# A change to a kernel

A Trainium2 kernel in raw Bass. Each change is traced through the code before it is run; then its result is given, and at the end why.

## The inputs

The reference program's inputs, by name, type and shape:

~~~text
x: float32 [32, 32, 256]
ctx_1024: float32 [32, 257, 256]
mask_1x1xSxS2_fk1: float32 [1, 1, 32, 257]
L0_xattn_Wq: float32 [256, 256]
L0_xattn_bq: float32 [256]
L0_xattn_Wk: float32 [256, 256]
L0_xattn_bk: float32 [256]
L0_xattn_Wv: float32 [256, 256]
L0_xattn_bv: float32 [256]
L0_xattn_Wo: float32 [256, 256]
L0_xattn_bo: float32 [256]
L0_attn_Wqkv: float32 [256, 768]
L0_attn_conv_w: float32 [256, 16, 4]
L0_attn_conv_b: float32 [256]
L0_attn_null_k: float32 [1, 1, 256]
L0_attn_null_v: float32 [1, 1, 256]
L0_attn_W_out: float32 [256, 256]
L0_attn_b_out: float32 [256]
L0_ffn_router_w: float32 [8, 256]
L0_ffn_w1: float32 [8, 1024, 256]
L0_ffn_b1: float32 [8, 1024]
L0_ffn_w2: float32 [8, 256, 1024]
L0_ffn_b2: float32 [8, 256]
L1_xattn_Wq: float32 [256, 256]
L1_xattn_Wk: float32 [256, 256]
L1_xattn_Wv: float32 [256, 256]
L1_xattn_Wo: float32 [256, 256]
L1_xattn_q_norm_w: float32 [16]
L1_xattn_k_norm_w: float32 [16]
L1_ffn_w_gate: float32 [256, 8]
L1_ffn_w1: float32 [8, 256, 512]
L1_ffn_w3: float32 [8, 256, 512]
L1_ffn_w2: float32 [8, 512, 256]
~~~

## The kernel

This version passes the check below. Parts that the changes do not touch are left out, as marked.

~~~python
from contextlib import ExitStack
import concourse.bass as bass
import numpy as np
from concourse import mybir
F32 = mybir.dt.float32
U32 = mybir.dt.uint32
I32 = mybir.dt.int32
ALU = mybir.AluOpType
ACT = mybir.ActivationFunctionType
AX_X = mybir.AxisListType.X
P = 128
B, T, D = 32, 32, 256
# ... lines 13 to 15 left out
NT = B * T // P
# ... lines 17 to 24 left out
TOPK = 2
EB = 4
NTILE = (TOPK * TOK + E_ * (P - 1)) // P
# ... lines 28 to 101 left out
def perceiver_block(nc, io, out):
    ctx = ExitStack()
    with ctx:
# ... lines 105 to 110 left out
        bank = [lower[:, i, :] for i in range(4)] + [upper[:, i, :] for i in range(4)]
        const = sb("const", [P, NCONST])
        vec = sb("vec", [P, NVEC])
        ident = const[:, C_IDENT:C_IDENT + P]
# ... lines 115 to 171 left out
        scattered = sem("scattered")
# ... lines 173 to 179 left out
        xs = [Signals(sem, f"cross{l}_") for l in range(2)]
        selfs = [Signals(sem, f"self{l}_") for l in range(2)]
# ... lines 182 to 184 left out
        ctxb = [ar.take(KC, QS) for _ in range(2)]
        dctx = [ar.take(KC, QB, LASTKEY) for _ in range(2)]
        ktb = [ar.take(KC, S) for _ in range(2)]
        vb = [ar.take(KW2, D) for _ in range(2)]
        kraw = [[ar.take(KW2, D) for _ in range(QB)] for _ in range(2)]
        ksq = [ar.take(KW2, D) for _ in range(2)]
        kn = [ar.take(KW2, D) for _ in range(2)]
        krope = [ar.take(KW2, D) for _ in range(2)]
# ... lines 193 to 199 left out
        probT = [ar.take(KW2, 4, P) for _ in range(2)]
# ... lines 201 to 203 left out
        xq = [ar.take(KC, QB, 2, T) for _ in range(2)]
        both = ar.take(KC, 2, P)
        joined, second = ar.take(KC, P), ar.take(KC, P)
        prob = [ar.take(4, S) for _ in range(2)]
# ... lines 208 to 218 left out
        KEYS_AHEAD = (2, 8)
        DIFF_AHEAD = (2, 7)
        SUMS_AHEAD, NORM_AHEAD, ROPE_AHEAD, TURN_AHEAD = 7, 3, 3, 2
# ... lines 222 to 233 left out
        mark = sb("mark", [1, 1])
# ... lines 235 to 245 left out
        kbd = [ar.take(KC, 8, KQ) for _ in range(2)]
        sc = [ar.take(2 * HG * HG, KQ) for _ in range(2)]
        scT = [ar.take(2 * HG, P) for _ in range(2)]
        vbd = [ar.take(D) for _ in range(2)]
        av = [ar.take(NH, HD) for _ in range(2)]
        avT = [ar.take(KC, P) for _ in range(2)]
        aft = [ar.take(2 * D) for _ in range(2)]
# ... lines 253 to 256 left out
        gram = [[ar.take(GH, P) for _ in range(2)] for _ in range(4)]
        gout = [ar.take(GH, P) for _ in range(2)]
        mixed = [ar.take(NH, HD) for _ in range(2)]
# ... lines 260 to 263 left out
        ew = [ar.take(max(EW)) for _ in range(EB)]
        eb1 = [ar.take(H0 // P) for _ in range(EB)]
        eh = [ar.take(H0 // P, P) for _ in range(2)]
        esilu = [ar.take(H1) for _ in range(2)]
        exs = [ar.take(D) for _ in range(EB)]
        exT = [ar.take(KC, P) for _ in range(2)]
        eys = [ar.take(D) for _ in range(2)]
        eyg = [[ar.take(D) for _ in range(TOPK)] for _ in range(NT)]
        zero = sb("zero", [P, D])
        onehot = [sb(f"onehot{i}", [P, NT, E_]) for i in range(TOPK)]
# ... lines 274 to 279 left out
        slotf = sb("slotf", [P, TOPK, NT])
        slot = sb("slot", [P, TOPK, NT], U32)
# ... lines 282 to 301 left out
        def _(sp):
# ... lines 303 to 333 left out
            def expert_traffic(l):
                q = ms
                base = l * NTILE
                def weights(m, k):
                    e = sp.value_load(tile_expert[0:1, bass.ds(m, 1)], min_val=0, max_val=E_ - 1)
                    sp.dma_start(ew[k][:, 0:EW[l]], io[f"ew{l}"][:, bass.ds(e * EW[l], EW[l])]).then_inc(q[f"w{k}"], 16)
                    if l == 0:
                        sp.dma_start(eb1[k], io["b1"][:, bass.ds(e * (H0 // P), H0 // P)]).then_inc(q[f"w{k}"], 16)
                def tokens(m, k):
                    sp.dma_start(exs[k], xslot[l][bass.ds(m * P, P), :]).then_inc(q[f"xs{k}"], 16)
                def store(m, k):
                    sp.wait_ge(q["dnc"], base + m + 1)
                    sp.dma_start(yslot[l][bass.ds(m * P, P), :], eys[k % 2]).then_inc(q[f"ys{k % 2}"], 16)
                sp.wait_ge(routed, ROUTED[l]["tiles"])
                weights(0, 0)
                weights(1, 1)
                sp.wait_ge(scattered, 16 * TOPK * NT * (l + 1))
                for k in range(EB):
                    tokens(k, k)
                for k in range(2, EB):
                    weights(k, k)
                def turn_over(m, k, more):
                    if more:
                        sp.wait_ge(q["xst"], base + m + 1)
                        tokens(m + EB, k)
                        sp.wait_ge(q["dnw"], base + m + 1)
                        weights(m + EB, k)
                    store(m, k)
                with sp.Fori(0, ROUNDS - 2) as it:
                    for k in range(EB):
                        turn_over(EB * it + k, k, True)
                for m in range((ROUNDS - 2) * EB, NTILE):
                    turn_over(m, m % EB, m + EB < NTILE)
            cross_loads(0)
            sp.dma_start(rw0[:, :, :], io["rw0"].rearrange("(c p) n -> p c n", p=P)).then_inc(weights_in, 16)
            sp.dma_start(b2sb[:, :], io["b2"]).then_inc(weights_in, 16)
            sp.dma_start(rw1[:, :, :], io["rw1"].rearrange("(c p) n -> p c n", p=P)).then_inc(weights_in, 16)
            sp.wait_ge(blank, 1)
            for l in range(2):
                sp.dma_start(xslot[l].rearrange("(t p) d -> p t d", p=P),
                             zero[:, :].unsqueeze(1).to_broadcast([P, NTILE, D])).then_inc(zeroed, 16)
            expert_traffic(0)
            sp.wait_ge(ms["dnw"], NTILE)
            cross_loads(1)
            expert_traffic(1)
            sp.wait_ge(x_ready, 6)
            sp.dma_start(out.rearrange("(t p) d -> p t d", p=P), x[:, :, :]).then_inc(out_stored, 16)
            sp.wait_ge(out_stored, 16)
        def after(eng, sem, value):
            if not isinstance(value, int) or value > 0:
                eng.wait_ge(sem, value)
        def slots(eng, slot, first, last=None):
            for s in range(first, 0 if last is None else last):
                slot(s // QB, s // QB % 2, s % QB, None)
            if last is not None:
                return
            for k in range(2):
                for j in range(QB):
                    slot(k, k, j, None)
            with eng.Fori(1, NT // 2 - 1) as it:
                for k in range(2):
                    for j in range(QB):
                        slot(2 * it + k, k, j, it)
            for k in range(2):
                for j in range(QB):
                    slot(NT - 2 + k, k, j, None)
        def quads(eng, body):
            for k in range(2):
                body(k, k, True)
            with eng.Fori(1, NT // 2 - 1) as it:
                for k in range(2):
                    body(2 * it + k, k, True)
            for k in range(2):
                body(NT - 2 + k, k, k == 0)
        def tiles(eng, body):
            for k in range(EB):
                body(k, k, 0, 2)
            with eng.Fori(1, ROUNDS - 1) as it:
                for k in range(EB):
                    body(EB * it + k, k, it, 2)
            for k in range(LAST):
                body(NTILE - LAST + k, k, ROUNDS - 1, min(2, LAST - 1 - k))
# ... lines 416 to 424 stand in the diff
                        for c in range(KC):
                            ins = nc.tensor.transpose(bank[b][:, (2 * t + c) * P:(2 * t + c + 1) * P],
                                                      xn[:, 2 * b + t, c * P:c * P + P], ident)
                    ins.then_inc(ln_turned, 1)
            def cross(l, early=False):
                q = xs[l]
                def last_values():
                    pe.wait_ge(lastkeys_loaded, 16 * KC)
                    for m in range(KC):
                        for c in range(KC):
                            ins = mm(bank[6][:, m * B:m * B + B], wkv[l][:, c, D + m * P:D + m * P + P], ctxl[:, c, :],
                                     start=(c == 0), stop=(c == KC - 1))
                    ins.then_inc(q["lvw"], 1)
                def last_keys():
                    for c in range(KC):
                        ins = mm(bank[7][0:B, 0:D], ctxl[:, c, :], wkv[l][:, c, 0:D], start=(c == 0), stop=(c == KC - 1))
                    ins.then_inc(q["lastkeys"], 1)
                def turn_last_keys():
                    pe.wait_ge(q["lastkeys"], 5)
                    for c in range(KC):
                        ins = nc.tensor.transpose(bank[5][:, c * B:c * B + B], lraw[0:B, c * P:c * P + P], ident[0:B, 0:B])
                    ins.then_inc(q["lastkeys"], 1)
                def emptied_before(n, k, j, w, kind):
                    b = batch(n, j)
                    n2, _, j2, _ = ahead(n, k, j, 0, TURN_AHEAD)
                    n3, _, j3, _ = ahead(n, k, j, 0, KEYS_AHEAD[l])
                    if kind == "values" and there(n3):
                        pe.wait_ge(q["kc"], KW2 * batch(n3, j3) + w + 1)
                    elif kind != "turned" and l == 1 and there(n2):
                        pe.wait_ge(q["tc"], KW2 * batch(n2, j2) + w + 1)
                    elif not isinstance(b, int) or b >= 0:
                        after(pe, q["vc"], KW2 * b + w + 1)
                    else:
                        after(pe, q["kc"], KW2 * (batch(n3, j3) - 1) + w + 1)
                def keys(n, k, j, it, w):
                    n2, k2, j2, pair = ahead(n, k, j, it, KEYS_AHEAD[l])
                    if not there(n2):
                        return
                    emptied_before(n, k, j, w, "keys")
                    if w == 0:
                        pe.wait_ge(q[f"ctx{k2}"], 16 * (pair + 1))
                    for c in range(KC):
                        if l == 0:
                            o, a, v = bank[6 + w][:, 0:S], wkv[l][:, c, w * P:w * P + P], ctxb[k2][:, c, j2 * S:j2 * S + S]
                        else:
                            o, a, v = bank[6 + w][:, 0:D], ctxb[k2][:, c, j2 * S + w * P:j2 * S + w * P + P], wkv[l][:, c, 0:D]
                        ins = mm(o, a, v, start=(c == 0), stop=(c == KC - 1))
                    ins.then_inc(q["kw"], 1)
                def turn_keys(n, k, j, it, w):
                    n2, k2, j2, pair = ahead(n, k, j, it, TURN_AHEAD)
                    if not there(n2):
                        return
                    emptied_before(n, k, j, w, "turned")
                    pe.wait_ge(q["krope"], batch(n2, j2) + 1)
                    for c in range(KC):
                        ins = nc.tensor.transpose(bank[6 + w][:, c * P:c * P + P], krope[j2 % 2][:, w, c * P:c * P + P], ident)
                    ins.then_inc(q["tw"], 1)
                def values(n, k, j, it, w):
                    n2, k2, j2, pair = ahead(n, k, j, it, 1)
                    if not there(n2):
                        return
                    emptied_before(n, k, j, w, "values")
                    if l == 1 and isinstance(n, int) and n == 1 and j < 2:
                        if j == 0 and w == 0:
                            pe.wait_ge(q["qrope"], 2)
                        for c in range(KC):
                            nc.tensor.transpose(bank[6 + w][:, D + c * P:D + c * P + P],
                                                xn[:, 4 + 2 * j + w, c * P:c * P + P], ident)
                    pe.wait_ge(q["dc"], batch(n2, j2) + 1)
                    for c in range(KC):
                        ins = mm(bank[6 + w][:, 0:D], dctx[k2][:, c, j2, w * P:w * P + P], wkv[l][:, c, D:2 * D],
                                 start=(c == 0), stop=(c == KC - 1))
                    ins.then_inc(q["vw"], 1)
                def scores(n, k, j, it):
                    n2, k2, j2, pair = ahead(n, k, j, it, 1)
                    if not there(n2):
                        return
                    b2 = batch(n2, j2)
                    if l == 0:
                        pe.wait_ge(q["kc"], KW2 * b2 + KW2)
# ... lines 505 to 511 left out
                    for i in range(4):
                        rows = slice(32 * i, 32 * i + 32)
                        for c in range(KC):
                            ins = mm(bank[i][64 * c:64 * c + 64, 0:S],
# ... lines 516 to 518 left out
                def turns(n, k, j, it, w):
# ... lines 520 to 525 left out
                    for i in range(4):
                        ins = nc.tensor.transpose(bank[4][:, i * P:i * P + P], prob[j % 2][:, i, w * P:w * P + P], ident)
                    ins.then_inc(q["turnw"], 1)
                def weigh(n, k, j, it):
# ... lines 530 to 538 left out
                    for c in range(KC):
                        for w in range(KW2):
                            for i in range(4):
                                mm(bank[5][32 * i:32 * i + 32, 64 * c:64 * c + 64],
                                   vb[j % 2][:, w, c * P + 32 * i:c * P + 32 * i + 32], probT[j % 2][:, w, i, 64 * c:64 * c + 64],
                                   start=(w == 0), stop=(w == KW2 - 1))
                    for i in range(4):
                        ins = mm(bank[5][32 * i:32 * i + 32, P:2 * P], rcp[j % 2][:, i:i + 1].to_broadcast([P, 32]), ident,
# ... lines 547 to 552 left out
                def output(n, k):
# ... lines 554 to 556 left out
                    for c in range(KC):
                        ins = mm(bank[5][:, 0:D], joined[:, c, :], wo[l][:, c, :], start=(c == 0), stop=(c == KC - 1))
# ... lines 559 to 586 left out
                if l == 0:
                    pe.wait_ge(wx_loaded[l], 48)
                    for i in range(4):
# ... lines 590 to 592 left out
                        for c in range(KC):
                            ins = mm(bank[4 + i % 2][:, :], wq[0][:, c, m * P:m * P + P], xnT[:, c, h * 512:h * 512 + 512],
# ... lines 595 to 600 left out
                elif early:
# ... lines 602 to 608 left out
                else:
                    for t in range(NT):
                        pe.wait_ge(ln_copied, 4 * 3 + t // 2 + 1)
                        after(pe, q["qc"], t - 1)
                        for c in range(KC):
                            ins = mm(bank[4 + t % 2][:, 0:D], xnT[:, c, t * P:t * P + P], wq[1][:, c, :],
# ... lines 615 to 620 left out
                    for b in range(2):
                        for t in range(2):
                            for c in range(KC):
                                ins = nc.tensor.transpose(bank[b][:, (2 * t + c) * P:(2 * t + c + 1) * P],
                                                          xn[:, 2 * b + t, c * P:c * P + P], ident)
# ... lines 626 to 630 left out
            def fold_output():
# ... lines 632 to 634 left out
                for o in range(KC):
                    for i in range(KC):
                        ins = nc.tensor.transpose(bank[4][:, o * D + i * P:o * D + i * P + P], wout[:, i, o * P:o * P + P], ident)
                ins.then_inc(q["wow"], 1)
                for o in range(KC):
                    ins = mm(bank[7][:, 0:D], vec[:, V_BO + o:V_BO + o + 1].to_broadcast([P, P]),
# ... lines 641 to 643 left out
                for i in range(KC):
                    for o in range(KC):
                        ins = mm(bank[5 + i][:, :], woT[:, o, i * P:i * P + P],
                                 const[:, C_CS + o * 2 * D:C_CS + (o + 1) * 2 * D], start=(o == 0), stop=(o == KC - 1))
                    ins.then_inc(q["wfw"], 1)
            def self_short():
                q = selfs[0]
                def project(i):
                    m, h = ITEMS[i]
                    after(pe, q["prc"], i - 1)
                    for c in range(KC):
                        ins = mm(bank[4 + i % 2][:, :], wqkv[:, c, m * P:m * P + P], xnT[:, c, h * 512:h * 512 + 512],
                                 start=(c == 0), stop=(c == KC - 1))
                    ins.then_inc(q["prw"], 1)
                def compress(kind, c):
                    for f in range(CF):
                        ins = mm(bank[(6, 0)[kind] + c][:, 0:B * (NKEY - 1)], bdw[:, c * CF + f, :],
                                 (kT, vT)[kind][:, c, f:TOK:CF], start=(f == 0), stop=(f == CF - 1))
                    ins.then_inc(q["cvw"], 1)
                def values(n):
                    after(pe, q["vbd"], n)
                    after(pe, q["normed"], n - 1)
                    for c in range(KC):
                        ins = nc.tensor.transpose(bank[0][0:KG, c * P:c * P + P], vcT[:, c, n, :, :].rearrange("p r k -> p (r k)"),
                                                  ident)
                    ins.then_inc(q["vrw"], 1)
                def scores(n):
                    pe.wait_ge(q["kbd"], KC * (n + 1))
                    after(pe, q["masked"], n)
                    for c in range(KC):
                        ins = mm(bank[4 + c][:, 0:8 * KQ], qT[:, c, n * P:n * P + P],
                                 kbd[n % 2][:, c, :, :].rearrange("p h k -> p (h k)"), start=True, stop=True)
                    ins.then_inc(q["sw"], 1)
                def turns(n):
# ... lines 678 to 680 left out
                    for a in range(2 * HG):
                        ins = nc.tensor.transpose(upper[0:KG, 2 + a // 4, (a % 4) * P:(a % 4) * P + P],
                                                  flat[:, KG * a:KG * a + KG], ident)
                    ins.then_inc(q["ptw"], 1)
                def weigh(n):
                    pe.wait_ge(q["ptc"], n + 1)
                    pe.wait_ge(q["vbd"], min(n + 2, NT))
                    for a in range(2 * HG):
                        at, end = HG * HD * a, min(HG * HD * (a + 1), D)
                        ins = mm(bank[0][:, D + at:D + end], scT[n % 2][0:KG, a, :], vbd[n % 2][0:KG, at:end],
                                 start=True, stop=True)
                    ins.then_inc(q["pvw"], 1)
                def turn_back(n):
# ... lines 694 to 696 left out
                    for c in range(KC):
                        ins = nc.tensor.transpose(bank[1][:, c * P:c * P + P], flat[:, c * P:c * P + P], ident)
                    ins.then_inc(q["avw"], 1)
                def along_channels(n):
                    pe.wait_ge(q["avc"], n + 1)
                    after(pe, q["ac"], n)
                    for c in range(KC):
                        ins = mm(bank[2][:, :], avT[n % 2][:, c, :], wf[:, c, :], start=(c == 0), stop=(c == KC - 1))
                    ins.then_inc(q["aw"], 1)
                def along_tokens(n):
                    pe.wait_ge(q["ac"], n + 1)
                    after(pe, q["yc"], n)
                    for c in range(2):
                        ins = mm(bank[3][:, 0:D], const[:, C_BD + c * P:C_BD + c * P + P], aft[n % 2][:, c * D:c * D + D],
# ... lines 711 to 723 left out
                pe.wait_ge(q["prc"], 8)
                for c in range(KC):
                    compress(1, c)
                pe.wait_ge(q["prc"], 12)
                scores(0)
                pe.wait_ge(q["cvc"], 4)
                pe.wait_ge(q["null"], 4)
                values(0)
                for n in range(NT):
                    turns(n)
                    if n:
                        turn_back(n - 1)
                    if n + 1 < NT:
                        scores(n + 1)
                        values(n + 1)
                    if n:
                        along_channels(n - 1)
                    weigh(n)
                    if n:
                        along_tokens(n - 1)
                turn_back(NT - 1)
                along_channels(NT - 1)
                along_tokens(NT - 1)
            def self_gram():
                q = selfs[1]
                def turn(t):
                    if t >= NT:
                        return
                    pe.wait_ge(ln_norm, 4 * NT + t + 1)
                    if t == 0:
                        pe.wait_ge(q["pads"], 1)
                    after(pe, q["turnc" if t % 2 == 0 else "turnd"], t // 2)
                    for r in range(GH):
                        ins = nc.tensor.transpose(bank[t % 2][:, r * P:r * P + P],
                                                  xpad[:, t, 4 * r:4 * r + 4, :].rearrange("p h d -> p (h d)"), ident)
                    ins.then_inc(q["turnw"], 1)
                def products(n):
                    if n >= NT:
                        return
                    pe.wait_ge(q["turnc" if n % 2 == 0 else "turnd"], n // 2 + 1)
                    after(pe, q["exp"], 4 * n)
                    for r in range(GH):
                        for g in range(4):
                            v = xpadT[PAD * g:PAD * g + PAD, r, n * P:n * P + P]
                            ins = mm(upper[:, g, r * P:r * P + P], v, v, start=True, stop=True)
                    ins.then_inc(q["sw"], 1)
                def weigh(n):
                    pe.wait_ge(q["keptv"], 2 * n + 2)
                    pe.wait_ge(q["keptg"], 2 * n + 2)
                    after(pe, q["outc"], n)
                    for r in range(GH):
                        for g in range(4):
                            ins = mm(bank[2][PAD * g:PAD * g + PAD, r * P:r * P + P], xpad[:, n, 4 * r + g, :],
                                     gram[g][n % 2][:, r, :], start=True, stop=True)
                    ins.then_inc(q["pvw"], 1)
                def turn_back(n):
                    pe.wait_ge(q["outc"], n + 1)
                    after(pe, q["normed"], n)
                    for r in range(GH):
                        ins = nc.tensor.transpose(bank[3][:, r * P:r * P + P], gout[n % 2][:, r, :], ident)
                    ins.then_inc(q["backw"], 1)
                turn(0)
                turn(1)
                products(0)
                for n in range(NT):
                    turn(n + 2)
                    products(n + 1)
                    if n:
                        turn_back(n - 1)
                    weigh(n)
                turn_back(NT - 1)
            def experts(l, s):
                q = ms
                base = l * NTILE
                nh = HC[l]
                rw = (rw0, rw1)[l]
                pe.wait_ge(ln_copied, 4 * (TURNS[s] + 1))
                pe.wait_ge(weights_in, 48)
                for t in range(NT):
                    for c in range(KC):
# ... lines 804 to 809 stand in the diff
                    .then_inc(ranked, 1)
                if l == 0:
                    pe.wait_ge(routed, ROUTED[l]["gate"])
                    for t in range(NT):
                        ins = nc.tensor.transpose(bank[4 + t // 4][0:E_, (t % 4) * P:(t % 4) * P + P], gate[:, t, :], ident)
                    ins.then_inc(ranked, 1)
                    pe.wait_ge(q["cwtc"], 2)
                    for t in range(NT):
                        after(pe, q["cwbc"], t - 1)
                        mm(bank[4 + t % 2][:, 0:D], gateT[:, t * P:t * P + P], b2sb[:, :], start=True, stop=True)\
                            .then_inc(q["cwb"], 1)
                    pe.wait_ge(q["cwbc"], NT)
                def turn(m, k, it):
                    pe.wait_ge(q[f"xs{k}"], 16 * (l * OF[k] + it + 1))
                    after(pe, q["xsc"], base + m)
                    for c in range(KC):
                        ins = nc.tensor.transpose(bank[0][:, c * P:c * P + P], exs[k][:, c * P:c * P + P], ident)
                    ins.then_inc(q["xst"], 1)
                def hidden(m, k, it):
                    pe.wait_ge(q["xsc"], base + m + 1)
                    pe.wait_ge(q[f"w{k}"], (32 if l == 0 else 16) * (2 * l * OF[k] + it + 1))
                    for half in range(2):
                        if l == 0:
                            after(pe, q["upc"], 2 * m + half - 1)
                        else:
                            after(pe, q["silu" if half == 0 else "upc"], (0 if half == 0 else 2 * base) + m)
                        for i in range(4):
                            for c in range(KC):
                                at = c * H0 + (4 * half + i) * P if l == 0 else half * KC * H1 + c * H1 + i * P
                                ins = mm(bank[1 + half][:, i * P:i * P + P], ew[k][:, at:at + P], exT[k % 2][:, c, :],
                                         start=(c == 0), stop=(c == KC - 1))
                        ins.then_inc(q["upw"], 1)
                def lower(m, k):
                    pe.wait_ge(q["upc"], 2 * base + (2 if l == 0 else 1) * (m + 1))
                    after(pe, q["dnc"], base + m - 1)
                    for i in range(nh):
                        at = EW[l] - nh * D + i * D
                        ins = mm(bank[4 + k % 2][:, 0:D], eh[k % 2][:, i, :], ew[k][:, at:at + D], start=(i == 0), stop=(i == nh - 1))
                    ins.then_inc(q["dnw"], 1)
                def ahead(by, m, k, it):
                    return m + by, (k + by) % EB, it + (k + by) // EB
                def body(m, k, it, more=2):
                    if more > 0:
                        hidden(*ahead(1, m, k, it))
# ... lines 854 to 859 stand in the diff
                tiles(pe, body)
            turn_xn(0)
            cross(0)
            fold_output()
            turn_xn(1)
            self_short()
            turn_xn(2)
            experts(0, 2)
            cross(1, early=True)
            turn_xn(3)
            cross(1)
            self_gram()
            turn_xn(5)
            experts(1, 5)
        @block.scalar
        def _(act):
            copy = ACT.Copy
            A = nc.scalar.activation
            def ln_root(s):
                act.wait_ge(ln_var, s + 1)
                A(ln_sd[:, :], ln_ve[:, :], ACT.Sqrt).then_inc(ln_std, 1)
            def ln_copy(s):
                for b in range(4):
                    act.wait_ge(ln_turned, 4 * TURNS[s] + b + 1)
                    A(xnT[:, :, 256 * b:256 * b + 256].rearrange("p c (t q) -> p t c q", t=2),
                      bank[b][:, :].rearrange("p (t c q) -> p t c q", t=2, c=KC), copy).then_inc(ln_copied, 1)
            def cross(l, early=False):
                q = xs[l]
                def last_values():
                    act.wait_ge(q["lvw"], 1)
                    for m in range(KC):
                        raw = bank[6][:, m * B:m * B + B]
                        if l == 0:
                            ins = A(vlast[l][:, m, :], raw, ACT.Identity, bias=vec[:, V_BV + m:V_BV + m + 1])
                        else:
                            ins = A(vlast[l][:, m, :], raw, copy)
                    ins.then_inc(q["lvc"], 1)
                def keys(n, k, j, it, w):
                    n2, k2, j2, pair = ahead(n, k, j, it, KEYS_AHEAD[l])
                    if not there(n2):
                        return
                    b2 = batch(n2, j2)
                    act.wait_ge(q["kw"], KW2 * b2 + w + 1)
                    if l == 1:
                        after(act, q["kn"], b2 - 2 * QB + 1)
                        A(kraw[k2][j2][:, w, :], bank[6 + w][:, 0:D], copy).then_inc(q["kc"], 1)
                        return
                    after(act, q["scores"], b2 - 1)
                    A(ktb[j2 % 2][:, w, :], bank[6 + w][:, 0:S], ACT.Identity, bias=vec[:, V_BK + w:V_BK + w + 1])\
                        .then_inc(q["kc"], 1)
                def squares(n, k, j, it):
                    n2, k2, j2, pair = ahead(n, k, j, it, SUMS_AHEAD)
                    if l == 0 or not there(n2):
                        return
                    b2 = batch(n2, j2)
                    act.wait_ge(q["kc"], KW2 * b2 + KW2)
                    after(act, q["ss"], b2 - 1)
                    A(ksq[j2 % 2], kraw[k2][j2], ACT.Square).then_inc(q["sq"], 1)
                def turned_keys(n, k, j, it, w):
                    n2, k2, j2, pair = ahead(n, k, j, it, TURN_AHEAD)
                    if l == 0 or not there(n2):
                        return
                    b2 = batch(n2, j2)
                    act.wait_ge(q["tw"], KW2 * b2 + w + 1)
                    after(act, q["scores"], b2 - 1)
                    A(ktb[j2 % 2][:, :, w * P:w * P + P], bank[6 + w][:, 0:D].rearrange("p (c r) -> p c r", c=KC), copy)\
                        .then_inc(q["tc"], 1)
                def values(n, k, j, it, w):
                    n2, k2, j2, pair = ahead(n, k, j, it, 1)
                    if not there(n2):
                        return
                    b2 = batch(n2, j2)
                    act.wait_ge(q["vw"], KW2 * b2 + w + 1)
                    if l == 1 and isinstance(n, int) and n == 1 and j < 2:
                        t = 4 + 2 * j + w
                        A(qT[:, :, t * P:t * P + P], bank[6 + w][:, D:2 * D].rearrange("p (c q) -> p c q", c=KC), copy)\
                            .then_inc(q["qtc"], 1)
                    after(act, q["pvw"], b2 - 1)
                    A(vb[j2 % 2][:, w, :], bank[6 + w][:, 0:D], copy).then_inc(q["vc"], 1)
                def exps(n, k, j, it, half):
# ... lines 940 to 996 left out
                elif early:
# ... lines 998 to 1137 left out
        def _(dve):
# ... lines 1139 to 1165 left out
            def cross(l, early=False):
# ... lines 1167 to 1275 left out
                def queries(half, step):
# ... lines 1277 to 1287 left out
                    elif step == 2:
# ... lines 1289 to 1297 left out
                def second_slot(n, k, j, it):
                    n0, k0, j0, _ = ahead(n, k, j, it, -1)
# ... lines 1300 to 1314 left out
                def slot(n, k, j, it):
# ... lines 1316 to 1318 left out
                    n0, k0, j0, _ = ahead(n, k, j, it, -1)
# ... lines 1320 to 1336 left out
                elif early:
# ... lines 1338 to 1443 left out
            def experts(l, s):
# ... lines 1445 to 1482 left out
                for i in range(TOPK):
# ... lines 1484 to 1506 left out
                for i in range(TOPK):
# ... lines 1508 to 1546 left out
                for t in range(NT):
                    dve.wait_ge(gathered[t // (NT // 2)], 16 * TOPK * (NT // 2) * (l + 1))
                    for i in range(TOPK):
# ... lines 1550 to 1565 left out
        def _(pool):
            G = nc.gpsimd
            own = Tally(pool_own)
            def cross(l):
                q = xs[l]
                def rope(dst, src, r, first, m, sem_name, base):
# ... lines 1572 to 1575 left out
                    G.tensor_tensor(turned[:, :, :, 0:8], of[:, :, :, 8:16], bc(HD, HD + 8), ALU.mult).then_inc(q["turned"], 1)
                    G.tensor_tensor(turned[:, :, :, 8:16], of[:, :, :, 0:8], bc(HD + 8, 2 * HD), ALU.mult).then_inc(q["turned"], 1)
                    G.tensor_tensor(straight, of, bc(0, HD), ALU.mult).then_inc(q["turned"], 1)
                    pool.wait_ge(q["turned"], 3 * base + 3)
                    G.tensor_tensor(dst, ka[0:r, 0:m, :], kb[0:r, 0:m, :], ALU.add).then_inc(q[sem_name], 1)
# ... lines 1581 to 1589 left out
                def last_column(n, k, j, it):
# ... lines 1591 to 1595 left out
                    G.tensor_copy(ktb[j2 % 2][:, :, LASTKEY:S], klast[:, :, bass.ds(b2, 1)]).then_inc(q["kl"], 1)
                def differ(n, k, j, it):
# ... lines 1598 to 1604 left out
                    G.tensor_tensor(dctx[k2][:, :, j2, :], of[:, :, 0:LASTKEY],
                                    of[:, :, LASTKEY:S].to_broadcast([P, KC, LASTKEY]), ALU.subtract).then_inc(q["dc"], 1)
                def spread(n, k, c):
                    after(pool, q["scores"], QB * (n - 1))
                    G.tensor_tensor(xq[k][:, c, :, :, :],
# ... lines 1610 to 1613 left out
                def slot(n, k, j, it):
                    if l == 1:
                        last_column(n, k, j, it)
                        if isinstance(n, int) and n == 1 and j == QB - 1:
                            pool.wait_ge(q["qtc"], 6)
                    differ(n, k, j, it)
                    if there(n) and there(n + 1) and j < KC:
                        spread(n + 1, k ^ 1, j)
                    rotate(n, k, j, it)
                if l == 0:
                    pool.wait_ge(const_loaded, 32)
                    slots(pool, slot, -KEYS_AHEAD[l], 0)
                    pool.wait_ge(q["qc"], 4)
                else:
                    pool.wait_ge(normw_loaded, 16)
                    for base, m_, dst in ((C_RQ, 1, 0), (C_RK, KW2 + 1, 32)):
                        which = 0 if base == C_RQ else 1
                        tab = const[:, base:base + 32 * m_].rearrange("p (m k) -> p m k", k=32)
                        o = ropew[:, dst:dst + 32 * m_].rearrange("p (m k) -> p m k", k=32)
                        for a, b, wa in ((0, 16, 0), (16, 24, 8), (24, 32, 0)):
                            wv = normw[:, which, wa:wa + b - a].unsqueeze(1).to_broadcast([P, m_, b - a])
                            ins = G.tensor_tensor(o[:, :, a:b], tab[:, :, a:b], wv, ALU.mult)
                            own.inc(ins)
                    pool.wait_ge(pool_own, own.n)
                    G.memset(mark[:, :], 0.0).then_inc(q["rw"], 1)
                    pool.wait_ge(q["lastkeys"], 4)
                    rope(lraw[0:B, :].unsqueeze(1), lsq[0:B, :].unsqueeze(1), B, KW2, 1, "lastkeys", 0)
                    pool.wait_ge(q["lastkeys"], 5)
                    slots(pool, slot, -KEYS_AHEAD[l], -TURN_AHEAD)
                    differ(-1, 1, QB - 2, None)
                    rotate(-1, 1, QB - 2, None)
                    pool.wait_ge(q["lastkeys"], 7)
                    last_column(-1, 1, QB - 2, None)
                    pool.wait_ge(q["qtc"], 2)
                for c in range(KC):
                    spread(0, 0, c)
                if l == 1:
                    slots(pool, slot, -1, 0)
                slots(pool, slot, 0)
            def self_short():
                q = selfs[0]
                pool.wait_ge(x_ready, 1)
                for v in sc:
                    own.inc(G.memset(v[:, NH:, :], 0.0))
                pool.wait_ge(pool_own, own.n)
                G.memset(mark[:, :], 0.0).then_inc(blanked, 1)
                pool.wait_ge(wa_loaded, 48)
                G.tensor_tensor(bdw.rearrange("p a (h o) -> p a h o", o=HD),
                                cw[:, :, :].unsqueeze(2).to_broadcast([P, KC * CF, 8, HD]),
                                const[:, C_HM1:C_HM1 + 8].unsqueeze(1).unsqueeze(3).to_broadcast([P, KC * CF, 8, HD]),
                                ALU.mult).then_inc(q["bdw"], 1)
                pool.wait_ge(q["cvc"], 2)
                pool.wait_ge(q["null"], 2)
                for n in range(NT):
                    after(pool, q["sw"], n - 1)
                    for c in range(KC):
                        mine = kcT[:, c, QB * n:QB * n + QB, :].rearrange("p b k -> p (b k)")
                        G.tensor_tensor(kbd[n % 2][:, c, :, :], mine.unsqueeze(1).to_broadcast([P, 8, KQ]),
                                        const[:, C_HM16:C_HM16 + 8].unsqueeze(2).to_broadcast([P, 8, KQ]), ALU.mult)\
                            .then_inc(q["kbd"], 1)
            def self_gram():
                q = selfs[1]
                pool.wait_ge(x_ready, 4)
                own.inc(G.memset(xpad[:, :, :, HD:HD + 1], 1.0))
                own.inc(G.memset(xpad[:, :, :, HD + 1:PAD], 0.0))
                pool.wait_ge(pool_own, own.n)
                G.memset(mark[:, :], 0.0).then_inc(q["pads"], 1)
                for n in range(NT):
                    for g in (1, 3):
                        pool.wait_ge(q["exp"], 4 * n + g + 1)
                        v = gram[g][n % 2]
                        G.tensor_tensor(v, v, keep.unsqueeze(1).to_broadcast([P, GH, P]), ALU.mult).then_inc(q["keptg"], 1)
            def experts(l, s):
                q = ms
                base = l * NTILE
                pool.wait_ge(zeroed, 32)
                pool.wait_ge(routed, ROUTED[l]["slots"])
                pool.wait_ge(ln_norm, NT * (s + 1))
                at = lambda i, t: bass.IndirectOffsetOnAxis(ap=slot[:, i, t:t + 1], axis=0)
                for t in range(NT):
                    for i in range(TOPK):
                        G.indirect_dma_start(out=xslot[l], out_offset=at(i, t), in_=xn[:, t, :], in_offset=None)\
                            .then_inc(scattered, 16)
                for k in range(2):
                    pool.wait_ge(q[f"ys{k}"], 16 * (l + 1) * ((NTILE + 1 - k) // 2))
                for t in range(NT):
                    for i in range(TOPK):
                        G.indirect_dma_start(out=eyg[t][i], out_offset=None, in_=yslot[l], in_offset=at(i, t))\
                            .then_inc(gathered[t // (NT // 2)], 16)
            cross(0)
            self_short()
            experts(0, 2)
            cross(1)
            self_gram()
            experts(1, 5)
def kernel(**inputs):
    import concourse.bacc as _bacc
    from concourse.bass_utils import run_bass_kernel_spmd as _run
    a = {k: np.asarray(v) for k, v in inputs.items()}
    cols = lambda v: v.reshape(-1, KC, P).transpose(2, 0, 1).reshape(P, -1)
    rows = lambda v: np.broadcast_to(v.reshape(1, -1), (P, v.size))
    chunks = lambda w: w.reshape(E_, -1, P, w.shape[2]).transpose(2, 0, 1, 3).reshape(P, E_, -1)
    expert_rows = lambda *w: np.concatenate([chunks(m) for m in w], 2).reshape(P, -1)
    kv = lambda k, v: np.concatenate([k, v], 1)
    arrays = {
        "x": a["x"].reshape(TOK, D),
        "ctxT": a["ctx_1024"].reshape(B * S, D).T,
        "mask": a["mask_1x1xSxS2_fk1"].reshape(T, S),
        "const": shape_constants(),
        "vec": np.concatenate([cols(a[n]) for n in ("L0_xattn_bq", "L0_xattn_bk", "L0_xattn_bv", "L0_attn_conv_b",
                                                    "L0_attn_b_out", "L0_attn_null_k", "L0_attn_null_v")], 1),
        "bo": rows(a["L0_xattn_bo"]),
        "w0q": a["L0_xattn_Wq"], "w0kv": kv(a["L0_xattn_Wk"], a["L0_xattn_Wv"]), "w0o": a["L0_xattn_Wo"],
        "w1q": a["L1_xattn_Wq"].T, "w1kv": kv(a["L1_xattn_Wk"].T, a["L1_xattn_Wv"].T), "w1o": a["L1_xattn_Wo"].T,
        "wqkv": a["L0_attn_Wqkv"], "wout": a["L0_attn_W_out"],
        "conv": a["L0_attn_conv_w"].reshape(KC, 8, HD, HD, CF).transpose(1, 3, 0, 4, 2).reshape(P, KC * CF, HD),
        "normw": np.stack([rows(a["L1_xattn_q_norm_w"]), rows(a["L1_xattn_k_norm_w"])], 1),
        "rw0": a["L0_ffn_router_w"].T, "rw1": a["L1_ffn_w_gate"],
        "b1": a["L0_ffn_b1"].reshape(E_, H0 // P, P).transpose(2, 0, 1).reshape(P, -1), "b2": a["L0_ffn_b2"],
        "ew0": expert_rows(a["L0_ffn_w1"].transpose(0, 2, 1), a["L0_ffn_w2"].transpose(0, 2, 1)),
        "ew1": expert_rows(a["L1_ffn_w1"], a["L1_ffn_w3"], a["L1_ffn_w2"]),
    }
    nc = _bacc.Bacc("TRN2", target_bir_lowering=False, num_devices=1)
    named, io = {}, {}
    for name, v in arrays.items():
        v = np.ascontiguousarray(v)
        named[f"in_{name}_dram"] = v
        io[name] = nc.dram_tensor(f"in_{name}_dram", v.shape, mybir.dt.from_np(v.dtype), kind="ExternalInput").ap()
    out = nc.dram_tensor("out_0_dram", (TOK, D), F32, kind="ExternalOutput").ap()
    perceiver_block(nc, io, out)
    r = _run(nc, [named], core_ids=[0])
    return r.results[0]["out_0_dram"].reshape(B, T, D)
~~~

## The check

Each version is built for the chip and then run in the instruction-level simulator with its race detector on. The run must end, and the outputs must be finite and agree with the reference within bounds. A version can fail by a data race, a semaphore race, a deadlock, NaN or inf, wrong values, a read of memory that it has not written, or a refusal by the build. The simulator fills memory that was never written with NaN and refuses most reads of bytes that still belong to an earlier tile. The race detector takes semaphore waits and drains, with what follows from them, as order. Queue order serves between TensorE's matmuls and transposes, except in the row-tile case below; on another engine it does not order a compute instruction's write after an earlier compute instruction's read, whatever the distance. It also counts as data races, when nothing orders them, two engines on one PSUM bank and 32-partition quadrant, reads included; two matmuls from different row tiles of one tiling mode into one bank and quadrant; and two Pool instructions in which different Q7 cores both read or both write the same 16 partitions, the cores being counted from each operand's start partition. A wait on an engine's compute instruction covers its earlier compute instructions. Most reads of SBUF or PSUM bytes last written under another tensor's name are refused, padding included.

## Change 1, to the kernel above

~~~diff
--- before.py
+++ after.py
@@ -416,9 +416,14 @@
         @block.tensor
         def _(pe):
             mm = nc.tensor.matmul
+            def keep_awake(b, count):
+                for _ in range(count):
+                    mm(bank[b][:, 0:P], ident, ident, start=True, stop=True)
             def turn_xn(s):
                 if s == 0:
                     pe.wait_ge(const_loaded, 32)
+                elif s in (2, 5):
+                    keep_awake(7, 11)
                 for b in range(4):
                     pe.wait_ge(ln_norm, 8 * s + 2 * b + 2)
                     for t in range(2):
@@ -804,6 +809,7 @@
                         ins = mm(bank[7][:, t * E_:t * E_ + E_], xnT[:, c, t * P:t * P + P], rw[:, c, :],
                                  start=(c == 0), stop=(c == KC - 1))
                 ins.then_inc(ranked, 1)
+                keep_awake(6, 22)
                 pe.wait_ge(routed, ROUTED[l]["hot"])
                 mm(bank[6][:, 0:NT * E_], const[:, C_TRI:C_TRI + P], chosen[:, :], start=True, stop=True)
                 mm(bank[6][:, P:P + NT * E_], const[:, C_ONES:C_ONES + P], chosen[:, :], start=True, stop=True)\
@@ -854,6 +860,8 @@
                     if more > 1:
                         turn(*ahead(2, m, k, it))
                     lower(m, k)
+                pe.wait_ge(scattered, 16 * (TOPK * NT * l + 12))
+                keep_awake(3, 22)
                 turn(0, 0, 0)
                 hidden(0, 0, 0)
                 turn(1, 1, 0)
~~~

### Trace

1. Hunks.
   - `keep_awake(b, count)` is new. It issues `count` matmuls of `ident` by `ident` into columns 0:128 of bank `b`, with no increment.
   - `turn_xn(s)` for s in (2, 5): 11 of them into bank 7, before the first `ln_norm` wait.
   - `experts`: 22 into bank 6, between `ins.then_inc(ranked, 1)` and the `routed` "hot" wait.
   - `experts`, before `turn(0, 0, 0)`: a new PE wait on `scattered` at `16 * (TOPK * NT * l + 12)`, then 22 matmuls into bank 3.

2. Operand legality. `ident` is 128 columns of `const`, in SBUF, and is already a transpose operand. The output is 128 fp32, 512 bytes, inside one 2 KiB bank, and each matmul is its own group with `start=True`. PE waits on `const_loaded` at 32 in `turn_xn(0)`, ahead of every call. All use partitions 0 to 127, so there is one row tile. Operands and shape are legal.

3. Bank 7 at s=2: can another engine still be reading it? `self_short` precedes. `compress` kind 0 writes banks 6 and 7, and its readers are covered by `pe.wait_ge(q["cvc"], 4)`. `turns(n)` writes `upper[0:KG, 2 + a // 4, ...]`, which reaches banks 6 and 7. Its evacuation is awaited in `weigh(n)` by `pe.wait_ge(q["ptc"], n + 1)`; the last is n=7, value 8. After that only banks 0 to 3 are written. Bank 7 is quiet.

4. Bank 7 at s=5: `self_gram` precedes, and `products(n)` fills banks 4 to 7. For n=7, `weigh(7)` waits `keptg` at 16. Pool's last increment for n=7 follows its wait on `exp` at 4*7+3+1 = 32, the full count, so the exps that read banks 4 to 7 are done.

5. Bank 6 in `experts`: steps 3 and 4 cover its earlier readers too. The router logits lie in bank 7, so whichever engine consumes them after `ranked` meets no PE write in bank 7. The later `mm(bank[6][:, 0:NT * E_], ...)` overwrites with `start=True` on the same queue, where the Trainium skill's PSUM page says matmuls complete in program order. Nobody is signalled to read bank 6 before those products. No conflict.

6. Bank 3 in `experts`: `turn_xn` wrote banks 0 to 3, and ACT's `ln_copy` reads them. PE already waited `ln_copied` at `4 * (TURNS[s] + 1)`, so all four copies are complete. Printed expert code uses bank 0 (`turn`), 1 and 2 (`hidden`), 4 and 5 (`lower`, gate, `cwb`), 6 and 7. Bank 3 is free.

7. Could the new wait hang? NT = 32*32//128 = 8 and TOPK = 2, so Pool issues 16 scatters of 16 per layer. The counts run 0 to 256, then to 512. The thresholds are 16*12 = 192 and 16*28 = 448, both reachable. Pool's loop depends on `zeroed`, `routed` "slots" and `ln_norm`; the PE rank matmuls stand before the new wait, and no printed Pool wait ahead of a layer's scatters needs that layer's expert turns. SP needs `scattered` at 256 before loading tokens. No cycle appears.

8. What does 192 identify? Pool's loop is `for t in range(NT): for i in range(TOPK):` with `G.indirect_dma_start(...)` and `.then_inc(scattered, 16)`, and no wait between issues. Sixteen DMAs are thus in flight on one semaphore. The DMA page of the Trainium skill says each posts sixteen separate +1 writes, one per engine; that engines finish independently; and that with two DMAs sharing a semaphore a threshold can be met by a later one's early completions. At 192, the increments may come from all of DMAs 0 to 11, or partly from 12 to 15. Does anything order them? The same page says the same queue does not order DMAs. So different increments can meet this wait.

9. Do other waits on DMA counts share this form? SP's wait on `scattered` is 256*(l+1), the full count. `gathered` is split into two semaphores, each awaited at 16*2*4*(l+1) = 128*(l+1), all that was issued. `xs{k}` is per slot, and a reload waits `xst` first. `weights_in` is awaited at 48, its three loads. The new wait alone stops part-way through an open batch. At l=1, the first 256 are settled, but 448 again falls among 16 open scatters.

10. Does it matter that only dummy matmuls follow? For values it does not: `turn(0, 0, 0)` still waits on `xs0`, loaded after SP's full wait. The ambiguity is in the wait itself, which the check counts as a semaphore race irrespective of what data follows.

11. Weighing: banks 3, 6 and 7, operands and progress all close. The remaining fault is the partial wait on `scattered`, present at l=0 on every schedule. The expected result is a semaphore race; the residual doubt is whether the detector treats Pool's queue of scatters as ordered increments.

Verdict before the run: it fails with a semaphore race (chance of passing: 12 in 100).

### Result

The version failed with a semaphore race.

~~~text
SemaphoreRace: PE (I-2940) waits for semaphore $122 scattered >= 192, which can be met by Pool (I-11454) (incremented it to 16), Pool (I-11457) (incremented it to 32), Pool (I-11460) (incremented it to 48), Pool (I-11463) (incremented it to 64), Pool (I-11466) (incremented it to 80), Pool (I-11469) (incremented it to 96), Pool (I-11472) (incremented it to 112), Pool (I-11475) (incremented it to 128), Pool (I-11478) (incremented it to 144), Pool (I-11481) (incremented it to 160), Pool (I-11484) (incremented it to 176), Pool (I-11487) (incremented it to 192) and also by Pool (I-11466) (incremented it to 80), Pool (I-11469) (incremented it to 96), Pool (I-11472) (incremented it to 112), Pool (I-11475) (incremented it to 128), Pool (I-11478) (incremented it to 144), Pool (I-11481) (incremented it to 160), Pool (I-11484) (incremented it to 176), Pool (I-11487) (incremented it to 192), Pool (I
~~~

## Trying a fix

Step 8 found it: PE's wait on `scattered` >= 192 counts 12 of 16 open Pool scatters, so the message, cut at its end, lists different sets reaching 192. The repair can count all 256 per layer, as SP does; step 9's other waits already count whole batches.

~~~diff
--- before.py
+++ after.py
@@ -861,5 +861,5 @@
                         turn(*ahead(2, m, k, it))
                     lower(m, k)
-                pe.wait_ge(scattered, 16 * (TOPK * NT * l + 12))
+                pe.wait_ge(scattered, 16 * TOPK * NT * (l + 1))
                 keep_awake(3, 22)
                 turn(0, 0, 0)
~~~

At 256 and 512 every scatter issued so far is needed, so only one set of increments meets each wait. Layer 1's scatters follow Pool's `ys` waits, whose stores need `dnc` and thus PE work after the first wait. Pool needs no expert `turn` of the same layer before its scatters, so no deadlock is expected. The dummy matmuls stay. The remaining risk is a PSUM conflict in banks 3, 6 or 7 through left-out lines, which the first error could have hidden. Chance of passing: 91 in 100.

The patched version passed the check.

The run confirms that full counts, 256 and 512, remove the ambiguous wait; the patched version was not run on a chip. It cures the fault and keeps all three `keep_awake` calls, but the bank 3 filler can no longer start at three quarters of each layer's scatter increments, while scatters are still open. The forecast's order through `dnc` guesses at left-out lines: no printed line increments it. No printed place needs the same mending.

## Why change 1 failed

The rule is in the Trainium skill's DMA page: DMAs in flight on one semaphore can fill each other's count, so a wait below all that is outstanding identifies no particular transfers. Before the change no printed PE line waited on `scattered`, and SP's printed wait took the full count.

On a chip the mixed count is real, but only unread matmuls into bank 3 hang on it: `turn` still waits on `xs{k}`, loaded after SP's full wait. So the harm is to the check only (not run on a chip).

The trace in hindsight. Step 8 decided it. The counts of steps 4, 7 and 9 hold as well: `keptg` 16, `exp` 32, 192 and 448, 256 per layer, 128 per `gathered` half.

Step 9's claim that the new wait alone stops part-way holds for the printed waits; some DMA waits are left out. Steps 3 to 6 close the banks on printed readers, with some evacuation code left out. The patched version keeps all three `keep_awake` calls, so their operands, banks and progress passed in the simulator.

The doubt in step 11 is settled: the detector does not order these Pool scatters' increments by their queue.

To carry over. When a wait is added on a semaphore that several unwaited DMAs increment, check that every increment it does not count is ordered after the wait or after the increments that it counts; a part-way count over open DMAs names no particular transfer, even if only filler work follows.
